# A change to a kernel

A Trainium2 kernel in raw Bass. Each change is traced through the code before it is run; then its result is given, and at the end why.

## The inputs

The reference program's inputs, by name, type and shape:

~~~text
x: float32 [3125, 256]
src: int32 [50000]
dst: int32 [50000]
edge_attr_16: float32 [50000, 16]
edge_type_3: int32 [50000]
node_type_6: int32 [3125]
L0_gnn_Wk: float32 [6, 256, 256]
L0_gnn_bk: float32 [6, 256]
L0_gnn_Wq: float32 [6, 256, 256]
L0_gnn_bq: float32 [6, 256]
L0_gnn_Wv: float32 [6, 256, 256]
L0_gnn_bv: float32 [6, 256]
L0_gnn_relation_pri: float32 [3, 8]
L0_gnn_Wa: float32 [3, 32, 32]
L0_gnn_Wm: float32 [3, 32, 32]
L0_gnn_ln_g: float32 [256]
L0_gnn_ln_b: float32 [256]
L0_mix_Wqkv: float32 [768, 256]
L0_mix_ln1_g: float32 [256]
L0_mix_ln1_b: float32 [256]
L0_mix_W1: float32 [256, 256]
L0_mix_b1: float32 [256]
L0_mix_W2: float32 [256, 256]
L0_mix_b2: float32 [256]
L0_mix_ln2_g: float32 [256]
L0_mix_ln2_b: float32 [256]
L0_ffn_attention_mask: float32 [8, 1, 1, 128]
L0_ffn_wr: float32 [256, 1]
L0_ffn_br: float32 [1]
L0_ffn_w1: float32 [256, 1024]
L0_ffn_b1: float32 [1024]
L0_ffn_w2: float32 [1024, 256]
L0_ffn_b2: float32 [256]
~~~

## The kernel

This version passes the check below. Parts that the changes do not touch are left out, as marked.

~~~python
from contextlib import ExitStack
import numpy as np
import concourse.bass as bass
import concourse.mybir as mybir
F32 = mybir.dt.float32
I32 = mybir.dt.int32
BF16 = mybir.dt.bfloat16
ALU = mybir.AluOpType
ACT = mybir.ActivationFunctionType
AX = mybir.AxisListType.X
ds = bass.ds
P = 128
N, D = 3125, 256
C = D // P
# ... lines 15 to 17 left out
NT = -(-N // P)
NP = NT * P
# ... lines 20 to 22 left out
EG = 4
BT = 2 * EG
NB = -(-E // (P * BT))
# ... lines 26 to 33 stand in the diff
KW = WN * ETY
NPASS = -(-N // (2 * WN))
ERAW = -(-ET // P)
UN, CG = 6, 3
# ... lines 38 to 43 stand in the diff
NCK = -(-NG // CG)
RW = 2 * WN
CR = CG * RW
HALF_AT = 5
H_OF = (2 * (HALF_AT + 1) * UN, NHG - 2 * (HALF_AT + 1) * UN)
H_AT = (0, H_OF[0])
HW = max(H_OF)
EARLY = 5
EARLY_AT = HALF_AT + 3
# ... lines 53 to 61 left out
EPS_LN, EPS_ATTN = 1e-5, 1e-6
# ... lines 63 to 69 left out
def build(nc, a, out):
    def scratch(name, shape, dt=F32):
        return nc.dram_tensor(name, shape, dt, kind="Internal").ap()
    kv_d = scratch("kv_scratch", (NP + NS * P, 2 * D))
# ... lines 74 to 79 stand in the diff
    x_d = a["x"]
    q_rows = q_d.rearrange("n (t d) -> (n t) d", d=D)
    with ExitStack() as ctx:
        def sb(name, shape, dt=F32):
            return ctx.enter_context(nc.sbuf_tensor(name, shape, dt))
        class Arena:
            def __init__(self, name, size):
                self.t, self.size, self.at = sb(name, [P, size]), size, 0
            def reset(self, at=0):
                self.at = at
            def take(self, *shape):
                n = int(np.prod(shape))
                v = self.t[:, self.at:self.at + n]
                self.at += n
                assert self.at <= self.size, self.at
                if len(shape) == 2:
                    return v.rearrange("p (a b) -> p a b", b=shape[1])
                if len(shape) == 3:
                    return v.rearrange("p (a b c) -> p a b c", b=shape[1], c=shape[2])
                if len(shape) == 4:
                    return v.rearrange("p (a b c d) -> p a b c d", b=shape[1], c=shape[2], d=shape[3])
                return v
        ident = sb("ident", [P, P])
        identb = sb("identb", [P, P], BF16)
# ... lines 104 to 109 stand in the diff
        wr = sb("wr", [P, D])
        br = sb("br", [P, 1])
        b1c = sb("b1c", [P, C])
# ... lines 113 to 118 left out
        nhalf = sb("nhalf", [P, NT])
# ... lines 120 to 134 left out
        tail_i = sb("tail_i", [P, 2], I32)
# ... lines 136 to 142 stand in the diff
        wall = big.take(NTY, C, 3 * D)
# ... lines 144 to 204 left out
# ... lines 205 to 219 stand in the diff
# ... lines 220 to 224 left out
        xr = edge.take(2, D)
        edge.reset()
        big.reset()
# ... lines 228 to 234 stand in the diff
        oneh = edge.take(RING, 2, P)
# ... lines 236 to 240 left out
# ... lines 241 to 246 stand in the diff
# ... lines 247 to 250 left out
        big.reset(kv_at + 2 * EG * 2 * D)
# ... lines 252 to 262 left out
# ... lines 263 to 268 stand in the diff
# ... lines 269 to 274 left out
# ... lines 275 to 280 stand in the diff
# ... lines 281 to 284 left out
# ... lines 285 to 292 stand in the diff
# ... lines 293 to 309 left out
        psum = ctx.enter_context(nc.psum_tensor("ps", [P, 8 * 512], F32))
        ps = [psum[:, i * 512:(i + 1) * 512] for i in range(8)]
        hslot = [psum[:, i * 1024:(i + 1) * 1024] for i in range(2)]
        stage_sems, stage_no, settled = [], [0], [None]
        def sem(name):
            stage_sems.append(nc.alloc_semaphore(name=f"s{stage_no[0]}_{name}"))
            return stage_sems[-1]
        def pair(name):
            return [sem(f"{name}0"), sem(f"{name}1")]
# ... lines 319 to 330 left out
            def at(self, d):
                j = self.k + d
                v = Tile(self.i + j // 2, j % 2, self.n)
                return None if isinstance(v.t, int) and not 0 <= v.t < self.n else v
# ... lines 335 to 337 left out
        def seen(eng, event, tile, unit=1):
            if tile is not None and isinstance(event, list):
                eng.wait_ge(event[tile.k], unit * (tile.i + 1))
            elif tile is not None:
                eng.wait_ge(event, tile.t + 1)
        def seen_all(eng, event, n, unit=1):
            seen(eng, event, Tile((n - 1) // 2, (n - 1) % 2, n), unit)
            seen(eng, event, Tile((n - 2) // 2, (n - 2) % 2, n), unit)
# ... lines 346 to 360 left out
        def at_least(eng, event, count):
            if count > 0:
                eng.wait_ge(event, count)
# ... lines 364 to 376 left out
        s_end, s_fresh = sem("tables_and_mix_stored"), sem("table_semaphores_cleared")
# ... lines 378 to 381 left out
        s_edges, s_types, s_x, s_w, s_wq, s_bd, s_vec = (sem(n) for n in (
# ... lines 383 to 390 left out
        s_var, s_rstd, s_pri = sem("variances"), sem("rstds"), sem("blocks_scaled")
# ... lines 392 to 397 left out
# ... lines 398 to 412 stand in the diff
        with nc.Block() as block:
            @block.sync
            def _(sp):
# ... lines 416 to 469 left out
                for t in range(ETY):
                    sp.dma_start(q_d[N:NP, t * D:(t + 1) * D], rows[LAST:P, NT - 1, :]).then_inc(s_padst, 16)
                def load_x(t):
                    if t is None:
                        return
                    seen(sp, m_out, t.at(-2))
                    n = P if t.t < NT - 1 else LAST
                    sp.dma_start(xr[0:n, t.k, :], x_d[t.t * P:t.t * P + n, :]).then_inc(m_xin[t.k], 16)
                def keep_mix(t):
# ... lines 479 to 484 stand in the diff
# ... lines 485 to 490 left out
# ... lines 491 to 496 stand in the diff
                seen_all(sp, g_qout, NS, 16)
                sp.sem_inc(s_end, 1)
            @block.gpsimd
            def _(pool):
# ... lines 501 to 504 left out
                pool.memset(rows[:, NT - 1, :], 0.0).then_inc(s_clear, 1)
# ... lines 506 to 575 left out
                def store_q(t):
                    if t is None:
                        return
# ... lines 579 to 608 stand in the diff
            def _(act):
# ... lines 610 to 616 left out
                def store_rows(t):
                    if t >= 0 and t % 5 == 4:
                        act.wait_ge(xn_done, t + 1)
                        act.dma_start(xn_d[(t - 4) * P:(t + 1) * P, :].rearrange("(t p) d -> p t d", p=P),
                                      rows[:, t - 4:t + 1, :]).then_inc(s_xnst, 16)
# ... lines 622 to 675 left out
                act.wait_ge(s_vec, 16 * N_VEC)
                def centre(t):
                    if t is None:
# ... lines 679 to 685 stand in the diff
                    if t is None:
                        return
                    seen(act, m_q, t)
                    seen(act, m_exp, t.at(-2))
                    act.activation(qmin[:, t.k, :], ps[2][:, 0:D], ACT.Relu, scale=-1.0).then_inc(m_min, 1)
                    seen(act, m_kf, t.at(-2))
                    seen(act, m_min, t)
                    act.activation(qexp[:, t.k, :], qmin[:, t.k, :], ACT.Exp, scale=-1.0).then_inc(m_exp, 1)
                def affine(t):
# ... lines 695 to 721 stand in the diff
            def _(pe):
                pe.wait_ge(s_const, 1)
                pe.wait_ge(s_tyf, 1)
                pe.transpose(ps[7][:, 0:NT], typ_t[0:NT, :], ident[0:NT, 0:NT]).then_inc(s_tyT, 1)
# ... lines 726 to 853 left out
                def mix_q(t):
# ... lines 855 to 861 left out
                    ins.then_inc(m_q, 1)
                def mix_t(t):
# ... lines 864 to 867 left out
                    seen(pe, m_kf, t)
                    seen(pe, m_tx, t.at(-1))
                    for ch in range(C):
# ... lines 871 to 907 stand in the diff
# ... lines 908 to 910 left out
# ... lines 911 to 920 stand in the diff
# ... lines 921 to 1027 left out
                def scaled_blocks():
                    dve.wait_ge(s_bias, 16 * N_BIAS)
# ... lines 1030 to 1036 stand in the diff
                            r = slice(hf * HP, (hf + 1) * HP)
# ... lines 1038 to 1042 left out
                    dve.sem_inc(s_pri, 1)
# ... lines 1044 to 1130 left out
                cm = Chain(dve, vmx)
# ... lines 1132 to 1138 left out
                def elu(t):
# ... lines 1140 to 1143 left out
                    dve.scalar_tensor_tensor(qf[:, t.k, :], ps[2][:, 0:D], 0.0, qexp[:, t.k, :], ALU.max, ALU.add
                                             ).then_inc(m_kf, 1)
                def attend(t):
# ... lines 1147 to 1153 left out
                    cm(dve.reciprocal(den[:, t.k, :], den[:, t.k, :]))
                    cm(dve.tensor_tensor(tx[:, t.k, :].rearrange("p (c h d) -> p c h d", c=C, d=DK),
                                         t3d[:, :, 0:P].rearrange("p c (h d) -> p c h d", d=DK),
                                         den[:, t.k, :].rearrange("p (c h d) -> p c h d", c=C, d=1).to_broadcast([P, C, 4, DK]),
                                         ALU.mult))
# ... lines 1159 to 1194 stand in the diff
            got = [sem(f"rows_in{k}") for k in range(RING)]
# ... lines 1196 to 1201 left out
            mk, mxd, mT, mr, mB, sbt, exd, zz, ws = (sem(n) for n in (
                "marked", "maxima", "maxima_turned", "maxima_known", "maxima_spread", "subtracted", "exponentials",
# ... lines 1204 to 1210 stand in the diff
                "fb_v_in", "fb_messages", "fb_sums", "fb_added", "fb_row_index", "fb_step", "fb_step_2", "fb_step_3"))
# ... lines 1212 to 1222 left out
            scr = ps[3][:, 0:2 * BT * H].rearrange("p (u k) -> p u k", u=2)
# ... lines 1224 to 1229 stand in the diff
                return eng.value_load(npass_i[0:1, 0:1], min_val=1, max_val=NPASS)
            @block.sync
            def _(sp):
# ... lines 1233 to 1238 left out
                def keys(b):
# ... lines 1240 to 1242 left out
                    at_least(sp, ab, 2 * (b - KRING) + 2)
                    rows_b = key_d[BT * b:BT * (b + 1), :].rearrange("(u h k) c -> h u (k c)", u=2, h=2)
# ... lines 1245 to 1250 stand in the diff
                q_window(1)
                keys(1)
                for b in range(1, NB):
# ... lines 1254 to 1261 stand in the diff
                        for hg in range(2):
# ... lines 1263 to 1268 left out
            def _(pool):
# ... lines 1270 to 1286 left out
                pool.wait_ge(yd, NG - RING)
                pool.sem_clear(range(table_sems[0].num, table_sems[-1].num + 1))
                pool.sem_inc(s_fresh, 1)
# ... lines 1290 to 1298 left out
# ... lines 1299 to 1304 stand in the diff
# ... lines 1305 to 1323 left out
            def _(act):
# ... lines 1325 to 1365 left out
                def keep_sums(g):
# ... lines 1367 to 1369 left out
# ... lines 1370 to 1381 stand in the diff
# ... lines 1382 to 1413 left out
# ... lines 1414 to 1419 stand in the diff
                        act.wait_ge(fb_b, 16 * 2 * BT * (b + 1))
                        settle(act)
                        act.dma_start(v_d[ds(b, 1), :, :].rearrange("b p (k d) -> p (b k) d", d=D),
                                      kv[:, 0:2, :, :].rearrange("p s k d -> p (s k) d")[:, :, D:2 * D]).then_inc(fb_d, 16)
# ... lines 1424 to 1429 left out
            def _(pe):
# ... lines 1431 to 1474 left out
                def turn_maxima(b):
# ... lines 1476 to 1479 left out
                    pe.transpose(ps[1][:, 0:P], mx[:, b % 2, :], ident[:, :]).then_inc(mT, 1)
# ... lines 1481 to 1487 left out
                def turn_bases(k):
                    pe.wait_ge(s_ed, 1 + k)
                    for part in range(2):
                        for o in range(2):
# ... lines 1492 to 1497 stand in the diff
# ... lines 1498 to 1502 left out
# ... lines 1503 to 1511 stand in the diff
# ... lines 1512 to 1538 left out
# ... lines 1539 to 1544 stand in the diff
                    pe.matmul(mB_ps, fb_mT[0:TH, :].to_broadcast([TH, P]), ident[0:TH, 0:TH],
# ... lines 1546 to 1563 left out
            def _(dve):
# ... lines 1565 to 1604 left out
                def subtract(b):
# ... lines 1606 to 1684 left out
                def search(chain, step, k):
# ... lines 1686 to 1691 left out
                    elif step < 4 + NT:
# ... lines 1693 to 1698 stand in the diff
# ... lines 1699 to 1703 left out
                    subtract(b - 1)
# ... lines 1705 to 1712 stand in the diff
# ... lines 1713 to 1716 left out
                subtract(NB - 2)
# ... lines 1718 to 1741 left out
# ... lines 1742 to 1747 stand in the diff
# ... lines 1748 to 1822 left out
# ... lines 1823 to 1837 stand in the diff
            ga_in, xn_in = ([sem(f"{n}{k}") for k in range(GR)] for n in ("agg_in", "xn_in"))
            ad, st3, v3, r3, g1, gs, st4, v4, r4, x3d, rwd, gt = (sem(n) for n in (
                "with_xn", "gnn_stats", "gnn_var", "gnn_rstd", "gained", "summed", "ffn_stats", "ffn_var", "ffn_rstd",
# ... lines 1841 to 1845 left out
            rows, cols = rows_c, cols_c
# ... lines 1847 to 1878 left out
            def _(sp):
                sp.wait_ge(s_fresh, 1)
                sp.wait_ge(s_zrow, 1)
                sp.wait_ge(ue, NG)
                def load_part(i):
# ... lines 1884 to 1890 stand in the diff
                    elif i < len(MIX_PARTS) + C + 2:
# ... lines 1892 to 1897 stand in the diff
# ... lines 1898 to 1901 left out
                def load_xn(t):
                    at_least(sp, ad, t - GR + 1)
                    sp.dma_start(xn[:, t % GR, :], xn_d[t * P:(t + 1) * P, :]).then_inc(xn_in[t % GR], 16)
                sp.dma_start(agg_d[0:P, :], zrow).then_inc(s_zst, 16)
# ... lines 1906 to 1911 stand in the diff
                    full = sum(1 for ck in range(ck0, chunks_through(k)) if chunk_groups(ck) == CG)
                    if full:
                        sp.dma_start(agg_d[W_AT + ck0 * CR:W_AT + (ck0 + full) * CR, :].rearrange("(c p) d -> p c d", p=CR),
                                     keep[0:CR, k % 2, 0:full, :]).then_inc(ck_st[k % 2], 16)
                    else:
                        n = chunk_groups(ck0) * RW
                        sp.dma_start(agg_d[W_AT + ck0 * CR:W_AT + ck0 * CR + n, :], keep[0:n, k % 2, 0, :]).then_inc(ck_st[k % 2], 16)
                    if k == HALF_AT + 1:
                        for i in range(2):
# ... lines 1921 to 1926 stand in the diff
                        store_totals(0, s_earlyst)
                        sp.wait_ge(sc_first, EARLY_AT)
                        sp.wait_ge(sc_second, EARLY_AT)
                        for t in range(GR):
                            load_xn(t)
                for i in range(2):
                    sp.wait_ge(ck_st[i], 16 * ((NU + 1 - i) // 2))
                load_heads(1)
# ... lines 1935 to 1942 left out
                for t in range(NT):
                    n = P if t < NT - 1 else LAST
                    sp.wait_ge(out_ok, t + 1)
                    sp.dma_start(out[t * P:t * P + n, :], rows[0:n, t, :]).then_inc(out_st, 16)
                sp.wait_ge(out_st, 16 * NT)
            @block.gpsimd
# ... lines 1949 to 1954 stand in the diff
# ... lines 1955 to 1977 left out
                def root(t, ready, mv, rs, done):
                    if not 0 <= t < NT:
                        return
                    pool.wait_ge(ready, t + 1)
                    pool.tensor_scalar(rs[:, t % 3, 1:2], mv[:, t % 3, 1:2], EPS_LN, None, ALU.add).then_inc(done, 1)
# ... lines 1983 to 1993 stand in the diff
                root(0, v4, mv4, rs4, r4)
                for i in range(2):
                    pool.wait_ge(ck_st[i], 16 * ((NU + 1 - i) // 2))
# ... lines 1997 to 2012 left out
            def _(act):
# ... lines 2014 to 2035 left out
                def gelu(p, q):
                    w = nodes_in(p)
                    at_least(act, y_in, period(p - 1)[0] if p else 0)
                    act.wait_ge(h_ps, p * NQ + q + 1)
                    for j in range(FS):
                        f = q * FS + j
                        ins = act.activation(fh[:, p % 2, f, 0:w], hslot[q % 2][:, j * GT * P:j * GT * P + w],
                                             ACT.Gelu_apprx_tanh, bias=fb1[:, f:f + 1])
                    ins.then_inc(hd, 1)
# ... lines 2045 to 2153 left out
            def _(dve):
# ... lines 2155 to 2167 left out
                def gnn_stats(i):
                    dve.wait_ge(ad, i + 1)
                    dve.bn_stats(sm3[:, i % 3, :], ga[:, i % GR, :]).then_inc(st3, 1)
                def gnn_var(i):
                    dve.wait_ge(st3, i + 1)
                    at_least(dve, r3, 2 * (i - 2))
                    dve.bn_aggr(mv3[:, i % 3, :], sm3[:, i % 3, :]).then_inc(v3, 1)
                def gained(i):
                    dve.wait_ge(v3, i + 1)
                    at_least(dve, rwd, i - 2)
# ... lines 2178 to 2183 stand in the diff
                                             ALU.add).then_inc(gs, 1)
                def ffn_stats(i):
                    dve.wait_ge(gs, i + 1)
                    dve.bn_stats(sm4[:, i % 3, :], gb[:, i % 3, :]).then_inc(st4, 1)
                def ffn_var(i):
                    dve.wait_ge(st4, i + 1)
                    at_least(dve, r4, 2 * (i - 2))
                    dve.bn_aggr(mv4[:, i % 3, :], sm4[:, i % 3, :]).then_inc(v4, 1)
# ... lines 2192 to 2242 left out
                for k in range(NU):
                    if k == 0 or (k + 1) * UN > NG - 4:
                        dve.wait_ge(ue, min(NG, max(NG - 4, (k + 1) * UN)))
                    at_least(dve, ck_ps, chunks_through(k - 2) if k > 1 else 0)
                    scale(dve, k, 0).then_inc(sc_first, 1)
                    scale(dve, k, 1).then_inc(sc_second, 1)
# ... lines 2249 to 2255 stand in the diff
                    normalise_pair(i)
# ... lines 2257 to 2359 left out
~~~

## The check

Each version is built for the chip and then run in the instruction-level simulator with its race detector on. The run must end, and the outputs must be finite and agree with the reference within bounds. A version can fail by a data race, a semaphore race, a deadlock, NaN or inf, wrong values, a read of memory that it has not written, or a refusal by the build. The simulator fills memory that was never written with NaN and refuses most reads of bytes that still belong to an earlier tile. The race detector takes semaphore waits and drains, with what follows from them, as order. Queue order serves between TensorE's matmuls and transposes, except in the row-tile case below; on another engine it does not order a compute instruction's write after an earlier compute instruction's read, whatever the distance. It also counts as data races, when nothing orders them, two engines on one PSUM bank and 32-partition quadrant, reads included; two matmuls from different row tiles of one tiling mode into one bank and quadrant; and two Pool instructions in which different Q7 cores both read or both write the same 16 partitions, the cores being counted from each operand's start partition. A wait on an engine's compute instruction covers its earlier compute instructions. Most reads of SBUF or PSUM bytes last written under another tensor's name are refused, padding included.

## Change 1, to the kernel above

~~~diff
--- before.py
+++ after.py
@@ -26,8 +26,8 @@
 ET = NB * BT
 NG = ET // EG
 NHG = 2 * NG
-RING = 7
-RING_BIG = RING - 1
+RING = 6
+RING_BIG = RING
 QRING = 4
 KRING = 2
 WN = 21
@@ -38,6 +38,7 @@
 MIX_PARTS = [(t, min(2, NT - t)) for t in range(0, NT, 2)]
 HP = P // 2
 SEARCH_AT = 6
+MIX_FROM = [8 + 3 * m // 2 for m in range(NT)]
 SEARCH_STEPS = 4 + NT + 4
 SELECT_STEPS = 1 + C + 1 + 4
 NU = -(-NG // UN)
@@ -74,6 +75,8 @@
     q_d = scratch("q_scratch", (NP + NS * P, ETY * D))
     xn_d = scratch("xn_scratch", (NP, D))
     mix_d = scratch("mix_scratch", (NP, D))
+    x1_d = scratch("mix_x1_scratch", (NT, P, D))
+    x2_d = scratch("mix_x2_scratch", (NP, D))
     agg_d = scratch("agg_scratch", (AR, D))
     v_d = scratch("edge_v_scratch", (NB, P, BT * D))
     key_d = scratch("key_scratch", (ET, P), BF16)
@@ -104,6 +107,8 @@
         ones = sb("ones", [P, P])
         wmix = sb("wmix", [P, 4 * C * D])
         wqT, w1T, w2T = (wmix[:, i * C * D:(i + 1) * C * D].rearrange("p (c o) -> p c o", c=C) for i in range(3))
+        x1e = wmix[:, 0:2 * D].rearrange("p (k d) -> p k d", d=D)
+        x2e = wmix[:, 3 * C * D:3 * C * D + 2 * D].rearrange("p (k d) -> p k d", d=D)
         vec_names = ["L0_gnn_ln_g", "L0_gnn_ln_b", "L0_mix_ln2_g", "L0_mix_ln2_b", "L0_mix_b2", "L0_ffn_b2",
                      "L0_mix_ln1_g", "L0_mix_ln1_b"]
         vecs = {n: sb("v_" + n, [P, D]) for n in vec_names}
@@ -136,7 +141,7 @@
         node_i3 = sb("node_i3", [P, NT], I32)
         step_f = sb("step_f", [P, NHG])
         big = Arena("big", NG * C * 2 * KW + RING_BIG * EG * 2 * D)
-        edge = Arena("edge", 7808)
+        edge = Arena("edge", 7992)
         rows_1 = big.take(NT, D + 1)
         rows = rows_1[:, :, 0:D]
         cols = big.take(C, NP)
@@ -205,15 +210,12 @@
         tx = big.take(2, D)
         xh = big.take(2, D)
         x1T = big.take(3, D)
-        hT = big.take(2, D)
         assert big.at <= rel_end
         big.reset(xs_at)
-        x2m = big.take(2, D)
         mo = big.take(2, D)
         den = big.take(2, H)
-        sts, mvs, rss = big.take(4, 6), big.take(4, 2), big.take(4, 2)
+        sts, mvs, rss = big.take(2, 6), big.take(2, 2), big.take(2, 2)
         nmr = big.take(2)
-        x1g = big.take(3, D)
         assert big.at <= mix_end
         tab_at = edge.at
         lane_of = edge.take(NT, P // 2).rearrange("p a b -> p (a b)").bitcast(BF16).rearrange("p (t m) -> p t m", m=P)
@@ -228,7 +230,7 @@
         ustore = big.take(NG, C, 2 * KW)
         kv_at = big.at
         kv = big.take(RING_BIG, EG, 2 * D)
-        kv_slots = [kv[:, s, :, :] for s in range(RING_BIG)] + [wmix[:, :].rearrange("p (k d) -> p k d", k=EG)]
+        kv_slots = [kv[:, s, :, :] for s in range(RING_BIG)]
         keyr = edge.take(KRING, P * 2).rearrange("p a b -> p (a b)").bitcast(BF16).rearrange("p (b u j) -> p b u j", u=2, j=2 * P)
         ohT = edge.take(2, 2 * P)
         dist = edge.take(2 * P)
@@ -241,6 +243,10 @@
         neg_key = edge.take(ET)
         iota_m, iota_mi = edge.take(64), edge.take(64).bitcast(I32)
         gap = edge.take(4, 64)
+        base_f = edge.take(NHG + 1)
+        hTe = edge.take(D)
+        x2s = edge.take(6)
+        assert edge.at <= NT * D + 32
         edge.reset()
         big.reset()
         fb_s = big.take(ET, H)
@@ -263,6 +269,7 @@
         fb_v = big.take(BT, D)
         fb_oh = big.take(BT, KW + 1)
         rows_c = edge.take(NT, D)
+        edge.take(32)
         selT = edge.take(C, ETY, P)
         sel96 = edge.take(TH)
         mneg = edge.take(1)
@@ -275,6 +282,7 @@
         node_f, last_f, cnt_f, is_head, no_row = (edge.take(NT) for _ in range(5))
         last_i, cnt_i = (edge.take(NT).bitcast(I32) for _ in range(2))
         junk = edge.take(NHG)
+        same_last = edge.take(NHG)
         edge.reset()
         big.reset(kv_at)
         fw1 = big.take(C, F)
@@ -285,8 +293,9 @@
         FSP_FREE = max(g for g in range(NG) if g % RING == (big.at - 1 - kv_at) // (EG * 2 * D)) + 1
         zrow = big.take(D)
         same_h = [vecs[name][0:HW, 0:NHG] for name in ("L0_mix_ln1_g", "L0_mix_ln1_b")]
-        same_t = [vecs[name][0:HW, 0:NHG] for name in ("L0_mix_ln2_g", "L0_mix_ln2_b")]
-        base_f = vecs["L0_mix_b2"][:, 0:NHG + 1]
+        x2v = vecs["L0_mix_ln1_g"][:, NHG:NHG + 2 * NT].rearrange("p (t k) -> p t k", k=2)
+        x2r = vecs["L0_mix_ln1_b"][:, NHG:NHG + NT]
+        same_t = [vecs["L0_mix_ln2_b"][0:HW, 0:NHG], same_last[0:HW, :]]
         heads, tails, total = wqT, w1T, w2T
         big.reset()
         cols_c = big.take(C, NP)
@@ -398,15 +407,15 @@
         g_T, g_Tc, g_w, g_kv, g_kvc, g_q, g_qc, g_qp, g_qpc = (
             sem(n) for n in ("g_T", "g_Tc", "g_weights", "g_kv", "g_kvc", "g_q", "g_qc", "g_qp", "g_qpc"))
         m_st = pair("mix_stored")
-        m_q, m_min, m_exp, m_kf, m_t, m_tx, m_r1, m_rs, m_xh, m_T, m_x1, m_h, m_g, m_y, m_c, m_r2, m_out = (
+        m_q, m_min, m_exp, m_kf, m_t, m_tx, m_r1, m_rs, m_xh, m_T, m_x1, m_out = (
             sem(n) for n in ("mix_q", "mix_min", "mix_exp", "mix_kf", "mix_t", "mix_tx", "mix_rstd_1", "mix_shift", "mix_xh",
-                             "mix_turned", "mix_x1", "mix_h", "mix_gelu", "mix_y", "mix_stats_2", "mix_rstd_2", "mix_out"))
+                             "mix_turned", "mix_x1", "mix_x_added"))
+        m_x1st = pair("mix_x1_stored")
         m_xin = pair("mix_x_in")
-        vmx, pmx, m_xg = sem("mix_step"), sem("mix_pool_step"), sem("mix_x1_gained")
+        vmx, pmx = sem("mix_step"), sem("mix_pool_step")
         N_VEC = 5
         mix_vecs = ["L0_mix_b2", "L0_mix_ln2_g", "L0_mix_ln2_b", "L0_gnn_ln_b"]
-        mix_vecs += [name for name in vec_names if name in ("L0_mix_ln1_g", "L0_mix_ln1_b")]
-        late_vecs = [name for name in vec_names if name not in mix_vecs]
+        late_vecs = [name for name in vec_names if name not in mix_vecs + ["L0_mix_ln1_g", "L0_mix_ln1_b"]]
         N_BIAS, N_LATE = 2 * NTY + len(mix_vecs) + 1, len(late_vecs) + 3
         PARTS, BY_DVE = (0, 5, 10, 15, NT), 10
         N_ROWS = 2 + len(vec_names) + 2
@@ -479,6 +488,8 @@
                     load_x(t.at(1))
                     seen(sp, m_out, t)
                     sp.dma_start(mix_d[t.t * P:(t.t + 1) * P, :], mo[:, t.k, :]).then_inc(m_st[t.k], 16)
+                    seen(sp, m_x1, t)
+                    sp.dma_start(x1_d[t.t, :, :], x1T[:, t.t % 3, :]).then_inc(m_x1st[t.k], 16)
                     if t.t == 2:
                         for name in late_vecs:
                             sp.dma_start(vecs[name][:, :], a[name].rearrange("(r d) -> r d", r=1).to_broadcast([P, D])
@@ -491,6 +502,7 @@
                 load_x(Tile(0, 0, NT))
                 flat(NT, keep_mix)
                 seen_all(sp, m_st, NT, 16)
+                seen_all(sp, m_x1st, NT, 16)
                 sp.wait_ge(s_late, 16 * N_LATE)
                 sp.wait_ge(s_padst, 16 * (ETY + ERAW))
                 sp.sem_inc(s_end, 1)
@@ -579,30 +591,20 @@
                     seen(pool, g_qpc, t)
                     pool.indirect_dma_start(q_d[:, :], where(t), tab_q[:, t.k, :], None).then_inc(g_qout[t.k], 16)
                 cm = Chain(pool, pmx)
-                def roots(t, ready, done, n):
+                def roots(t, ready, done):
                     if t is None:
                         return
                     seen(pool, ready, t)
-                    j = 2 * n + t.k
+                    j = t.k
                     cm(pool.tensor_scalar(rss[:, j, 1:2], mvs[:, j, 1:2], EPS_LN, None, ALU.add))
                     pool.tensor_tensor(rss[:, j, 0:1], rss[:, j, 1:2], nhalf[:, 0:1], ALU.pow).then_inc(done, 1)
-                def gained(t):
-                    if t is None:
-                        return
-                    if t.t == 0:
-                        pool.wait_ge(s_pri, 1)
-                    seen(pool, m_xh, t)
-                    seen(pool, m_c, t.at(-3))
-                    pool.tensor_tensor(x1g[:, t.t % 3, :], xh[:, t.k, :], vecs["L0_mix_ln1_g"][:, :], ALU.mult).then_inc(m_xg, 1)
                 load(Tile(0, 0, NS))
                 load(Tile(0, 1, NS))
                 for s in range(NS + 1):
                     t, m = Tile(s // 2, s % 2, NS), Tile(s // 2, s % 2, NT)
-                    roots(m.at(-5), m_c, m_r2, 1)
-                    gained(m.at(-2))
                     load(t.at(2))
                     store_kv(t.at(0))
-                    roots(m.at(-1), m_tx, m_r1, 0)
+                    roots(m.at(-1), m_tx, m_r1)
                     store_q(t.at(-1))
                 seen_all(pool, g_kvout, NS, 16)
             @block.scalar
@@ -679,7 +681,6 @@
                         return
                     seen(act, m_rs, t)
                     seen(act, m_T, t.at(-2))
-                    seen(act, m_xg, t.at(-2))
                     act.activation(xh[:, t.k, :], tx[:, t.k, :], ACT.Identity, bias=nmr[:, t.k:t.k + 1],
                                    scale=rss[:, t.k, 0:1]).then_inc(m_xh, 1)
                 def elu(t):
@@ -695,27 +696,17 @@
                     if t is None:
                         return
                     seen(act, m_T, t)
-                    seen(act, m_y, t.at(-3))
+                    seen(act, m_x1st, t.at(-3), 16)
                     for ch in range(C):
                         ins = act.activation(x1T[:, t.t % 3, ch * P:(ch + 1) * P], ps[6][:, ch * P:(ch + 1) * P], ACT.Identity,
                                              bias=ln1b[:, ch:ch + 1], scale=ln1g[:, ch:ch + 1])
                     ins.then_inc(m_x1, 1)
-                def gelu(t):
-                    if t is None:
-                        return
-                    seen(act, m_h, t)
-                    seen(act, m_y, t.at(-2))
-                    for j in range(C):
-                        ins = act.activation(hT[:, t.k, j * P:(j + 1) * P], ps[7][:, j * P:(j + 1) * P], ACT.Gelu,
-                                             bias=b1c[:, j:j + 1])
-                    ins.then_inc(m_g, 1)
                 for s in range(NS + 1):
                     t, m = Tile(s // 2, s % 2, NS), Tile(s // 2, s % 2, NT)
                     centre(m.at(-2))
                     elu(m.at(0))
                     affine(m.at(-2))
                     weights(t.at(1))
-                    gelu(m.at(-3))
                     turn_in(t.at(1))
                     q_out(t.at(-1))
             @block.tensor
@@ -871,37 +862,14 @@
                         ins = pe.matmul(ps[5][:, ch * 132:(ch + 1) * 132], qf[:, t.k, ch * P:(ch + 1) * P], kvd[:, ch, :],
                                         start=True, stop=True)
                     ins.then_inc(m_t, 1)
-                def mix_h(t):
-                    if t is None:
-                        return
-                    if t.t == 0:
-                        pe.wait_ge(s_vec, 16 * N_VEC)
-                    seen(pe, m_x1, t)
-                    seen(pe, m_g, t.at(-1))
-                    for o in range(C):
-                        for ch in range(C):
-                            ins = pe.matmul(ps[7][:, o * P:(o + 1) * P], w1T[:, ch, o * P:(o + 1) * P],
-                                            x1T[:, t.t % 3, ch * P:(ch + 1) * P], start=(ch == 0), stop=(ch == C - 1))
-                    ins.then_inc(m_h, 1)
                 def mix_turn(t):
                     if t is None:
                         return
                     seen(pe, m_xh, t)
                     seen(pe, m_x1, t.at(-1))
-                    seen(pe, m_c, t.at(-3))
                     for ch in range(C):
                         ins = pe.transpose(ps[6][:, ch * P:(ch + 1) * P], xh[:, t.k, ch * P:(ch + 1) * P], ident[:, :])
                     ins.then_inc(m_T, 1)
-                def mix_y(t):
-                    if t is None:
-                        return
-                    seen(pe, m_g, t)
-                    seen(pe, m_x1, t.at(2))
-                    seen(pe, m_c, t.at(-1))
-                    y_ps = ps[6][:, 0:D]
-                    pe.matmul(y_ps, hT[:, t.k, 0:P], w2T[:, 0, :], start=True, stop=False)
-                    ins = pe.matmul(y_ps, hT[:, t.k, P:2 * P], w2T[:, 1, :], start=False, stop=True)
-                    ins.then_inc(m_y, 1)
                 for s in range(NS + 1):
                     t, m = Tile(s // 2, s % 2, NS), Tile(s // 2, s % 2, NT)
                     mix_q(m.at(0))
@@ -911,10 +879,8 @@
                     mix_t(m.at(-1))
                     mix_turn(m.at(-2))
                     queries(t.at(0))
-                    mix_h(m.at(-3))
                     turn_in(t.at(1))
                     by_type(t.at(-1))
-                    mix_y(m.at(-4))
             @block.vector
             def _(dve):
                 c = Chain(dve, vc)
@@ -1030,7 +996,6 @@
                     dve.wait_ge(s_bd, 16 * (P // DK) * 2)
                     c(dve.tensor_tensor(vecs["L0_mix_ln2_b"][:, :], vecs["L0_mix_ln2_b"][:, :], vecs["L0_gnn_ln_b"][:, :],
                                         ALU.add))
-                    c(dve.tensor_tensor(vecs["L0_mix_b2"][:, :], vecs["L0_mix_b2"][:, :], vecs["L0_mix_ln1_b"][:, :], ALU.add))
                     c(dve.tensor_scalar(pri[:, :], pri[:, :], float(1.0 / np.sqrt(DK).astype(np.float32)), None, ALU.mult))
                     for ch in (1, 0):
                         for hf in range(2):
@@ -1159,36 +1124,19 @@
                     cm(dve.tensor_tensor(tx[:, t.k, :], tx[:, t.k, :], rows[:, t.t, :], ALU.add))
                     cm(dve.bn_stats(sts[:, t.k, :], tx[:, t.k, :]))
                     dve.bn_aggr(mvs[:, t.k, :], sts[:, t.k, :]).then_inc(m_tx, 1)
-                def residual(t):
+                def with_x(t):
                     if t is None:
                         return
-                    seen(dve, m_y, t)
-                    seen(dve, m_out, t.at(-2))
-                    seen(dve, m_xg, t)
-                    cm(dve.tensor_tensor(x2m[:, t.k, :], ps[6][:, 0:D], x1g[:, t.t % 3, :], ALU.add))
-                    cm(dve.tensor_tensor(x2m[:, t.k, :], x2m[:, t.k, :], vecs["L0_mix_b2"][:, :], ALU.add))
-                    cm(dve.bn_stats(sts[:, 2 + t.k, :], x2m[:, t.k, :]))
-                    dve.bn_aggr(mvs[:, 2 + t.k, :], sts[:, 2 + t.k, :]).then_inc(m_c, 1)
-                def finish(t):
-                    if t is None:
-                        return
-                    seen(dve, m_c, t)
-                    cm(dve.scalar_tensor_tensor(x2m[:, t.k, :], x2m[:, t.k, :], mvs[:, 2 + t.k, 0:1], vecs["L0_mix_ln2_g"][:, :],
-                                                ALU.subtract, ALU.mult))
                     seen(dve, m_xin, t, 16)
-                    cm(dve.tensor_tensor(xr[:, t.k, :], xr[:, t.k, :], vecs["L0_mix_ln2_b"][:, :], ALU.add))
-                    seen(dve, m_r2, t)
                     seen(dve, m_st, t.at(-2), 16)
-                    dve.scalar_tensor_tensor(mo[:, t.k, :], x2m[:, t.k, :], rss[:, 2 + t.k, 0:1], xr[:, t.k, :],
-                                             ALU.mult, ALU.add).then_inc(m_out, 1)
+                    dve.tensor_tensor(mo[:, t.k, :], xr[:, t.k, :], vecs["L0_mix_ln2_b"][:, :], ALU.add).then_inc(m_out, 1)
                 for s in range(NS + 1):
                     t, m = Tile(s // 2, s % 2, NS), Tile(s // 2, s % 2, NT)
-                    residual(m.at(-5))
                     ty = kv_out(t.at(0))
                     elu(m.at(0))
                     q_bias_in(t.at(0), ty)
                     attend(m.at(-1))
-                    finish(m.at(-5))
+                    with_x(m.at(-2))
                     shift(m.at(-1))
             table_sems = stage_sems[first_of_tables:]
             settled[0] = sem("settled_edges")
@@ -1204,7 +1152,14 @@
                 "totals", "weights"))
             s_ed, s_zk = sem("edge_consts"), sem("totals_kept")
             s_baseT = sem("bases_turned")
+            x1in, x2st = pair("x1_in"), pair("x2_stored")
+            hp, hk, yp, yr, ya, yv, yg = (sem(n) for n in (
+                "mix_h_ps", "mix_h_gelu", "mix_y_ps", "mix_y_row", "mix_y_stats", "mix_y_var", "mix_y_gained"))
             vd, pd = sem("edge_step"), sem("edge_pool_step")
+            assert [s.num for s in table_sems] == list(range(table_sems[0].num, table_sems[-1].num + 1))
+            for s in table_sems:
+                nc.release_semaphore(s)
+            stage_no[0] += 1
             fb_a, fb_b, fb_c, fb_d, fb_e, fb_f1, fb_g = (sem(n) for n in (
                 "fb_index", "fb_rows", "fb_scores", "fb_v_kept", "fb_maxima", "fb_spread", "fb_totals"))
             fb_h, fb_i, fb_j, fb_k, fb_l, fb_v1, fb_v2, fb_v3 = (sem(n) for n in (
@@ -1224,6 +1179,9 @@
             wgt = ps[3][:, 2 * BT * H:4 * BT * H].rearrange("p (u k) -> p u k", u=2)
             qr_ps = [psum[:, (4 + 2 * u) * 512:(6 + 2 * u) * 512] for u in range(2)]
             fac_ps = [ps[7][:, 0:ETY * NB], ps[0][:, 0:ETY * NB]]
+            h_ps_e, y_ps_e = ps[0][:, 0:D], ps[0][:, D:2 * D]
+            def mix_tiles(b, lag):
+                return [m for m in range(NT) if MIX_FROM[m] + lag == b]
             def in_range(g):
                 return 0 <= g < NG
             def passes_of(eng):
@@ -1245,6 +1203,12 @@
                     for hg in range(2):
                         sp.dma_start(keyr[64 * hg:64 * hg + 64, s, :, :], rows_b[hg:hg + 1, :, :].to_broadcast([64, 2, 2 * P])
                                      ).then_inc(kin[s], 16)
+                def load_x1(m):
+                    at_least(sp, yp, m - 1)
+                    sp.dma_start(x1e[:, m % 2, :], x1_d[m, :, :]).then_inc(x1in[m % 2], 16)
+                def store_x2(m):
+                    sp.wait_ge(yg, m + 1)
+                    sp.dma_start(x2_d[m * P:(m + 1) * P, :], x2e[:, m % 2, :]).then_inc(x2st[m % 2], 16)
                 sp.wait_ge(s_end, 2)
                 keys(0)
                 q_window(0)
@@ -1254,8 +1218,13 @@
                     keys(b + 1)
                     q_window(2 * b)
                     q_window(2 * b + 1)
+                    for m in mix_tiles(b, 2):
+                        load_x1(m)
+                    for m in mix_tiles(b, 4):
+                        store_x2(m)
                 n = passes_of(sp)
                 with sp.If(n > 1):
+                    sp.wait_ge(s_fresh, 1)
                     sp.wait_ge(fb_d, 16 * (NB + 1))
                     sp.wait_ge(fb_p, 1)
                     with sp.Fori(0, NPASS) as r:
@@ -1299,6 +1268,7 @@
                 assert c.n == SELECT_STEPS
                 n = passes_of(pool)
                 with pool.If(n > 1):
+                    pool.wait_ge(s_fresh, 1)
                     pool.wait_ge(fb_a, 1)
                     pool.iota(base_i[:, :], pattern=[[WN, NHG]], base=0, channel_multiplier=0)
                     pool.iota(fb_acc.bitcast(I32).rearrange("p a b -> p (a b)")[:, 0:KW + 1], pattern=[[1, KW + 1]], base=0,
@@ -1370,12 +1340,21 @@
                     act.activation(ustore[:, g, :, :].rearrange("p c (g k) -> p c g k", g=2),
                                    sums_of(g).rearrange("p (c g k) -> p c g k", c=C, g=2)[:, :, :, 0:KW], ACT.Copy
                                    ).then_inc(ue, 1)
+                def mix_gelu(m):
+                    act.wait_ge(hp, m + 1)
+                    at_least(act, yp, m)
+                    for j in range(C):
+                        ins = act.activation(hTe[:, j * P:(j + 1) * P], h_ps_e[:, j * P:(j + 1) * P], ACT.Gelu,
+                                             bias=b1c[:, j:j + 1])
+                    ins.then_inc(hk, 1)
                 act.wait_ge(s_end, 2)
                 distances(0)
                 for b in range(-1, NB - 1):
                     keep_sums(2 * b - 4)
                     if b >= 0:
                         distances(2 * b + 2)
+                    for m in mix_tiles(b, 1):
+                        mix_gelu(m)
                     keep_rows(2 * b - 3)
                     exponentials(b - 1)
                     onehots(2 * b)
@@ -1414,6 +1393,7 @@
                 keep_sums(NG - 1)
                 n = passes_of(act)
                 with act.If(n > 1):
+                    act.wait_ge(s_fresh, 1)
                     act.wait_ge(s_zk, 1)
                     act.sem_inc(fb_d, 16)
                     with act.Fori(0, NB) as b:
@@ -1492,6 +1472,23 @@
                             ins = pe.matmul(ps[0][0:HW, 2 * o + part:2 * o + part + 1],
                                             base_f[0:1, H_AT[part] + o:H_AT[part] + o + HW], ones[0:1, 0:1], start=True, stop=True)
                     ins.then_inc(s_baseT, 1)
+                def mix_h(m):
+                    pe.wait_ge(x1in[m % 2], 16 * (m // 2 + 1))
+                    at_least(pe, yr, m)
+                    for o in range(C):
+                        for ch in range(C):
+                            ins = pe.matmul(h_ps_e[:, o * P:(o + 1) * P], w1T[:, ch, o * P:(o + 1) * P],
+                                            x1e[:, m % 2, ch * P:(ch + 1) * P], start=(ch == 0), stop=(ch == C - 1))
+                    ins.then_inc(hp, 1)
+                def mix_y(m):
+                    pe.wait_ge(hk, m + 1)
+                    for ch in range(C):
+                        pe.matmul(y_ps_e, hTe[:, ch * P:(ch + 1) * P], w2T[:, ch, :], start=(ch == 0), stop=False)
+                    for ch in range(C):
+                        ins = pe.matmul(y_ps_e[:, ch * P:(ch + 1) * P], x1e[:, m % 2, ch * P:(ch + 1) * P], ident[:, :],
+                                        start=False, stop=(ch == C - 1))
+                    ins.then_inc(yp, 1)
+                pe.wait_ge(s_vec, 16 * N_VEC)
                 pe.wait_ge(s_end, 2)
                 pe.wait_ge(s_ed, 1)
                 for b in range(-1, NB - 1):
@@ -1503,9 +1500,13 @@
                     window_sums(2 * b - 3)
                     spread_maxima(b - 1)
                     turn_sums(2 * b - 3)
+                    for m in mix_tiles(b, 1):
+                        mix_y(m)
                     totals(b - 1)
                     target_rows(2 * b + 2)
                     window_sums(2 * b - 2)
+                    for m in mix_tiles(b, 0):
+                        mix_h(m)
                 target_rows(NG - 1)
                 turn_sums(NG - 6)
                 turn_maxima(NB - 2)
@@ -1539,6 +1540,7 @@
                 turn_sums(NG - 1)
                 n = passes_of(pe)
                 with pe.If(n > 1):
+                    pe.wait_ge(s_fresh, 1)
                     pe.wait_ge(fb_e, 1)
                     pe.transpose(ps[1][:, 0:P], mx[:, 0, :], ident[:, :]).then_inc(fb_e, 1)
                     pe.wait_ge(fb_e, 3)
@@ -1693,6 +1695,20 @@
                         last_base(chain, step - 4)
                     elif step < SEARCH_STEPS:
                         node_rows(chain, step - 4 - NT)
+                def mix_row(m):
+                    dve.wait_ge(yp, m + 1)
+                    at_least(dve, x2st[m % 2], 16 * (m // 2))
+                    dve.tensor_tensor(x2e[:, m % 2, :], y_ps_e, vecs["L0_mix_b2"][:, :], ALU.add).then_inc(yr, 1)
+                def mix_stats(m):
+                    dve.wait_ge(yr, m + 1)
+                    dve.bn_stats(x2s, x2e[:, m % 2, :]).then_inc(ya, 1)
+                def mix_var(m):
+                    dve.wait_ge(ya, m + 1)
+                    dve.bn_aggr(x2v[:, m, :], x2s).then_inc(yv, 1)
+                def mix_gain(m):
+                    dve.wait_ge(yv, m + 1)
+                    dve.scalar_tensor_tensor(x2e[:, m % 2, :], x2e[:, m % 2, :], x2v[:, m, 0:1], vecs["L0_mix_ln2_g"][:, :],
+                                             ALU.subtract, ALU.mult).then_inc(yg, 1)
                 first_index(c)
                 float_bases(c)
                 for b in range(NB - 1):
@@ -1705,8 +1721,15 @@
                     head_sums(2 * b + 1)
                     weights(b - 1)
                     mark(b)
+                    for m in mix_tiles(b, 1):
+                        mix_row(m)
                     messages(2 * b - 2)
+                    for m in mix_tiles(b, 1):
+                        mix_stats(m)
                     messages(2 * b - 1)
+                    for m in mix_tiles(b, 1):
+                        mix_var(m)
+                        mix_gain(m)
                     if b >= SEARCH_AT:
                         search(c, b - SEARCH_AT, 1)
                 products(NG - 2)
@@ -1742,6 +1765,7 @@
                 factors(c, 1)
                 n = passes_of(dve)
                 with dve.If(n > 1):
+                    dve.wait_ge(s_fresh, 1)
                     dve.wait_ge(s_zk, 1 + C)
                     dve.wait_ge(ue, NG)
                     c1, c2, cw = Chain(dve, fb_v1), Chain(dve, fb_v2), Chain(dve, fb_f2)
@@ -1823,15 +1847,13 @@
                     negate_maximum(c1)
                     factors(c1, 2)
                     dve.wait_ge(s_zk, 1 + 2 * C)
-            assert [s.num for s in table_sems] == list(range(table_sems[0].num, table_sems[-1].num + 1))
-            for s in table_sems:
-                nc.release_semaphore(s)
-            stage_no[0] += 1
             vc, pc = sem("vector_step"), sem("pool_step")
             s_zrow, s_zst = sem("zero_row"), sem("zero_row_stored")
             sc_first, sc_second, ck_ps, ck_kept = (sem(n) for n in (
                 "scaled_first", "scaled_second", "rows_ps", "rows_kept"))
-            ck_st, mix_in = pair("rows_stored"), sem("mix_in")
+            ck_st, mix_in = pair("rows_stored"), [sem(f"x_rows_in{j}") for j in range(3)]
+            x2in, x2g, rp = pair("x2_in"), sem("x2_scaled"), sem("rows_prepared")
+            s_x2r = sem("x2_rstds")
             s_fw, s_head, s_tails = sem("ffn_weights_in"), pair("heads_in"), pair("tails_in")
             s_total, s_totalk, s_totalst = pair("totals_ps"), pair("totals_kept"), sem("totals_stored")
             s_earlyst = sem("early_totals_stored")
@@ -1884,7 +1906,7 @@
                     if i < len(MIX_PARTS):
                         t, n = MIX_PARTS[i]
                         sp.dma_start(rows[:, t:t + n, :], mix_d[t * P:(t + n) * P, :].rearrange("(t p) d -> p t d", p=P)
-                                     ).then_inc(mix_in, 16)
+                                     ).then_inc(mix_in[i % 3], 16)
                     elif i < len(MIX_PARTS) + C:
                         ch = i - len(MIX_PARTS)
                         sp.dma_start(fw1[:, ch, :], a["L0_ffn_w1"][ch * P:(ch + 1) * P, :]).then_inc(s_fw, 16)
@@ -1892,6 +1914,11 @@
                         j = (i - len(MIX_PARTS) - C) * FS
                         sp.dma_start(fw2[:, j:j + FS, :], a["L0_ffn_w2"][j * P:(j + FS) * P, :].rearrange("(j p) d -> p j d", p=P)
                                      ).then_inc(s_fw, 16)
+                def load_x2(t):
+                    if t >= NT:
+                        return
+                    at_least(sp, rp, t - 1)
+                    sp.dma_start(x2e[:, t % 2, :], x2_d[t * P:(t + 1) * P, :]).then_inc(x2in[t % 2], 16)
                 def load_heads(part):
                     at = W_AT + H_AT[part] * WN
                     sp.dma_start(heads[0:H_OF[part], part, :],
@@ -1906,6 +1933,10 @@
                 sp.dma_start(agg_d[P:W_AT, :], zrow[0:W_AT - P, :]).then_inc(s_zst, 16)
                 load_part(0)
                 load_part(1)
+                for i in range(2):
+                    sp.wait_ge(x2st[i], 16 * ((NT + 1 - i) // 2))
+                load_x2(0)
+                load_x2(1)
                 for k in range(NU):
                     sp.wait_ge(ck_kept, chunks_through(k))
                     ck0 = k * (UN // CG)
@@ -1921,6 +1952,8 @@
                             sp.wait_ge(ck_st[i], 16 * ((HALF_AT + 2 - i) // 2))
                         load_heads(0)
                     load_part(k + 2)
+                    load_x2(2 * k + 2)
+                    load_x2(2 * k + 3)
                     if k == EARLY_AT:
                         sp.wait_ge(s_zst, 32)
                         sp.wait_ge(s_totalk[0], 1)
@@ -1949,6 +1982,22 @@
             def _(pool):
                 c = Chain(pool, pc)
                 pool.wait_ge(s_fresh, 1)
+                def prepare_row(t):
+                    if t >= NT:
+                        return
+                    pool.wait_ge(x2in[t % 2], 16 * (t // 2 + 1))
+                    x2 = x2e[:, t % 2, :]
+                    pool.tensor_scalar(x2, x2, x2r[:, t:t + 1], None, ALU.mult).then_inc(x2g, 1)
+                    pool.wait_ge(mix_in[t // 2 % 3], 16 * (t // 6 + 1))
+                    pool.wait_ge(x2g, t + 1)
+                    pool.tensor_tensor(rows[:, t, :], rows[:, t, :], x2, ALU.add).then_inc(rp, 1)
+                pool.wait_ge(yv, NT)
+                pool.tensor_scalar(x2v[:, :, 1], x2v[:, :, 1], EPS_LN, None, ALU.add).then_inc(s_x2r, 1)
+                pool.wait_ge(s_x2r, 1)
+                pool.tensor_tensor(x2r, x2v[:, :, 1], nhalf[:, :], ALU.pow).then_inc(s_x2r, 1)
+                pool.wait_ge(s_x2r, 2)
+                for t in range(2 * (HALF_AT + 1)):
+                    prepare_row(t)
                 pool.wait_ge(s_zst, 32)
                 for i in range(2):
                     pool.wait_ge(ck_st[i], 16 * ((HALF_AT + 2 - i) // 2))
@@ -1983,11 +2032,15 @@
                     pool.wait_ge(done, 2 * t + 1)
                     pool.tensor_tensor(rs[:, t % 3, 0:1], rs[:, t % 3, 1:2], nhalf[:, 0:1], ALU.pow).then_inc(done, 1)
                 load_tails(0)
+                for t in range(2 * (HALF_AT + 1), 2 * EARLY_AT):
+                    prepare_row(t)
                 pool.wait_ge(sc_first, EARLY_AT)
                 pool.wait_ge(sc_second, EARLY_AT)
                 pool.wait_ge(s_earlyst, 16)
                 for t in range(EARLY):
                     gather(t)
+                for t in range(2 * EARLY_AT, NT):
+                    prepare_row(t)
                 root(0, v3, mv3, rs3, r3)
                 root(1, v3, mv3, rs3, r3)
                 root(2, v3, mv3, rs3, r3)
@@ -2178,6 +2231,7 @@
                     dve.scalar_tensor_tensor(gb[:, i % 3, :], ga[:, i % GR, :], mv3[:, i % 3, 0:1], vecs["L0_gnn_ln_g"][:, :],
                                              ALU.subtract, ALU.mult).then_inc(g1, 1)
                 def with_rows(i):
+                    dve.wait_ge(rp, i + 1)
                     dve.wait_ge(r3, 2 * i + 2)
                     dve.wait_ge(g1, i + 1)
                     dve.scalar_tensor_tensor(gb[:, i % 3, :], gb[:, i % 3, :], rs3[:, i % 3, 0:1], rows[:, i, :], ALU.mult,
@@ -2249,7 +2303,6 @@
                     if k in STATS_AT:
                         stats_of(k - STATS_AT[0])
                         gained(k - STATS_AT[0])
-                dve.wait_ge(mix_in, 16 * len(MIX_PARTS))
                 first_three()
                 n = 0
                 for i in range(3, NT, 2):
~~~

### Trace

1. The hunks, in order.
 - Constants: `RING` 7 to 6, `RING_BIG` stays 6; `MIX_FROM` is new.
 - DRAM scratch `x1_d`, `x2_d`. SBUF views `x1e` (wmix 0:512, over `wqT`) and `x2e` (wmix fourth quarter).
 - `edge` 7808 to 7992; table-stage `hT`, `x2m`, `x1g` go, `sts/mvs/rss` halve; `kv_slots` loses wmix.
 - `base_f`, `hTe`, `x2s` enter `edge`; a 32 pad follows `rows_c`; `same_last` is added; `x2v`, `x2r` sit in the ln1 vectors.
 - Semaphores `m_h, m_g, m_y, m_c, m_r2, m_xg` go; `m_x1st` comes; vector lists change.
 - Table stage: x1 is stored, and the MLP, `gained`, `residual`, `finish` go; `with_x` writes `mo`.
 - Edge stage: `x1in, x2st, hp, hk, yp, yr, ya, yv, yg`; table semaphores are released earlier; `s_fresh` waits enter each fallback; loads, gelu, `mix_h`, `mix_y` and row statistics run on bank 0.
 - Last stage: `mix_in` becomes three semaphores; `load_x2` on SP, `prepare_row` on Pool, and `rp` in `with_rows`.

2. Table stage. `affine(t)` writes `x1T[:, t.t % 3, :]` after `seen(act, m_x1st, t.at(-3), 16)`, and SP stores that slot after `seen(sp, m_x1, t)`. For t=3 the wait is the store of t=0, so the slot is free. `mix_turn` loses its `m_c` wait; bank 6 reads by ACT remain covered by `seen(pe, m_x1, t.at(-1))`, and `y_ps` no longer uses bank 6. `centre` loses `m_xg`, whose only reader of `xh`, `gained`, is removed. `with_x` overwrites `mo` after `m_st` of t-2, and SP reloads `xr` after `m_out` of t-2. These close.

3. Edge matmuls. Does the identity addition keep the residual right? `x1e` has features on partitions and nodes on the free axis; `pe.matmul(y_ps_e[:, ch*P...], x1e chunk, ident)` gives nodes by features with `start=False`. The one `start=True` covers all 256 columns, and by the Trainium skill's PSUM page later matmuls without the flag add where the bit is set. x1 holds the ln1 bias already, so dropping `ln1_b` from `b2` agrees. `h_ps_e` and `y_ps_e` share bank 0; the next `mix_h(m)` waits `yr >= m`, after DVE's read, and `mix_y` waits `hk`, after ACT's read. Closed for these accesses. The other bank 0 users lie partly in left-out lines.

4. Edge rings. `load_x1(m)` waits `yp >= m-1`, so slot m%2 was consumed by `mix_y(m-2)`. `mix_row(m)` waits `x2st[m%2] >= 16*(m//2)`: m=2 needs 16, the store of m=0. `MIX_FROM` runs 8, 9, 11, 12, ..., 44. Tile 0: `mix_h` at PE b=8, gelu, `mix_y` and `mix_row` at b=9. `mix_y(0)` stands before `window_sums(2*b-2)`, and `mix_row` before `messages(2*b-2)`, so the two do not wait crosswise. SP's `load_x1(0)` at b=10 follows `keys(11)`, which needs `ab >= 20`; the lines that raise `ab` are left out. No fault shows.

5. Released semaphores. The `fb_*` semaphores may now take table numbers. Pool clears them and then increments `s_fresh`; every fallback body begins with a wait `s_fresh, 1`, and Pool clears in its own order before its body. The assertion on contiguous numbers moved up with the release. Closed on the printed lines.

6. `base_f` and `hTe` lie under `rows_c`. SP writes rows only after `sp.wait_ge(ue, NG)`, which follows the last `turn_sums`; the hidden call positions of `turn_bases` decide the rest. `x2v` occupies columns from NHG on, beside `same_h` at 0:NHG, so they are disjoint.

7. Last stage, three `mix_in` semaphores: can part i+3's increments satisfy the wait for part i? Part k+2 is issued at trip k, after `load_x2(2*k+1)` of the trip before waited `rp >= 2k`. Its predecessor on the semaphore is part k-1, tiles 2k-2 and 2k-1, both prepared by then. At k=1, part 3 follows `rp >= 2`. `prepare_row` waits `16*(t//6+1)`; t=24 is part 12, semaphore 0, count 80. Consistent. `x2in` is safe too: `load_x2(t)` waits `rp >= t-1`, so tile t-2 has been used.

8. Does SP's wait on `rp` fit Pool's order? At trip k SP requires `rp >= 2k+1` for `load_x2(2*k+2)` and `rp >= 2k+2` for `load_x2(2*k+3)`. `HALF_AT`=5, `EARLY_AT`=8, NT=25.
 - Pool first runs t in `range(2 * (HALF_AT + 1))`, t=0..11, so `rp` reaches 12. SP at k=5 asks 11 and 12: met.
 - Pool then waits for the stores of k=0..5 (48 on each `ck_st`), which SP issued already. After `load_tails(0)` it runs t=12..15 and `rp` reaches 16.
 - SP at k=6 asks 13 and 14; x2 tiles 12 and 13 were issued at k=5: met. At k=7 it asks 15 and 16: met.
 - SP at k=8 calls `load_x2(18)`, which is `at_least(sp, rp, 17)`. Tile 18 is below NT, so the wait is real.

9. Who makes `rp` 17? Only `prepare_row(16)`, in `for t in range(2 * EARLY_AT, NT)`. On Pool this loop comes after `pool.wait_ge(s_earlyst, 16)` and the gathers. The printed increment of `s_earlyst` is SP's `store_totals(0, s_earlyst)`, inside `if k == EARLY_AT:`. That block stands after `load_x2(2 * k + 2)` and `load_x2(2 * k + 3)` in the same trip.
 So SP at k=8 waits for `rp >= 17`, and Pool with `rp`=16 waits for the store that SP has not issued. Each waits on the other, whatever the timing.

10. Could another path break the cycle? Pool's lines from `load_tails(0)` to the final `prepare_row` loop are printed without a gap, and `rp` is incremented nowhere else in the printed code. The semaphore's name and its sole passed use tie `s_earlyst` to that SP call. The loop does reach k=8: `EARLY_AT` is a trip the passing code needs for its early gathers. DVE's `with_rows` waits `rp, i + 1` too, so it would stall behind the same point.

11. Weighing. Steps 2 to 7 find no fault in the printed lines, with some hidden neighbours left unsettled. Steps 8 to 10 give a cycle between SP and Pool in the last stage that holds on every schedule. The forecast is a deadlock at trip k=8.

Verdict before the run: it deadlocks (chance of passing: 3 in 100).

### Result

The version deadlocked.

~~~text
DeadlockException: Deadlock detected!
simulate(): machine quiescent with 6 timeline(s) still parked — deadlock:
  Core 0: PL waits for SP, SP waits for PL.
  The program has branches, so an instruction said to be still to come may never run.
  Core 0: PL is stuck at I-17582 (RegisterMove, just before kernel.py:2024): s2_early_totals_stored (Sem143) is 0 and must be >= 16. SP I-17342 (DMACopy, kernel.py:1928) would add 16, but comes 3 instructions after I-17337, where SP is stuck.
  Core 0: SP is stuck at I-17337 (DMACopy, kernel.py:1921): s2_rows_prepared (Sem131) is 16 and must be >= 17. PL I-17600 (TensorTensor, kernel.py:1993) would add 1, but comes 12 instructions after I-17582, where PL is stuck; 8 more instructions would add to it.
  Core 0: PE is stuck at I-18488 (EventSemaphore, just before kernel.py:2130): s2_rows_kept (Sem122) is 22 and must be >= 23. ACT I-18008 (Activation, kernel.py:2072) would add 1, but ACT is stuck at it; 10 more instructions would add to it.
  Core 0: ACT is stuck at I-18008 (Activation, kernel.py:2072): s2_rows_stored1 (Sem124) is 64 and must be >= 80. SP I-17354 (DMACopy, kernel.py:1945) would add 16, but comes 13 instructions after I-17337, where SP is stuck; 3 more instructions would add to it.
  Core 0: DVE is stuck at I-19246 (EventSemaphore, just before kernel.py:2220): s2_agg_in0 (Sem144) is 0 and must be >= 16. PL I-17583 (DMACopy, kernel.py:2024) would add 16, but comes 1 instruction after I-17582, where PL is stuck; 3 more instructions would add to it.
~~~

## Trying a fix

Step 9's cycle: SP stuck at line 1921, `s2_rows_prepared` 16 of 17; PL before line 2024, `s2_early_totals_stored` 0 of 16. Trip 8 needs `rp` 17 and 18 before Pool's early wait. Extending the middle loop supplies both and keeps SP's prefetch order.

~~~diff
--- before.py
+++ after.py
@@ -2033,5 +2033,5 @@
                     pool.tensor_tensor(rs[:, t % 3, 0:1], rs[:, t % 3, 1:2], nhalf[:, 0:1], ALU.pow).then_inc(done, 1)
                 load_tails(0)
-                for t in range(2 * (HALF_AT + 1), 2 * EARLY_AT):
+                for t in range(2 * (HALF_AT + 1), 2 * (EARLY_AT + 1)):
                     prepare_row(t)
                 pool.wait_ge(sc_first, EARLY_AT)
@@ -2040,5 +2040,5 @@
                 for t in range(EARLY):
                     gather(t)
-                for t in range(2 * EARLY_AT, NT):
+                for t in range(2 * (EARLY_AT + 1), NT):
                     prepare_row(t)
                 root(0, v3, mv3, rs3, r3)
~~~

Rows 16 and 17 need x2 tiles issued at trip 7 and part 8 issued at trip 6, so `rp` reaches 18 before Pool waits for `s_earlyst`. SP then passes both loads at trip 8 and stores the totals. Row 18 onward follows the early gathers, with its inputs already issued. No space or count changes. The remaining risk is a second fault in the left-out tail, which the run had not reached; a pass is likely. Chance of passing: 80 in 100.

The patched version passed the check.

The run confirms that the cycle is gone and nothing it hid fails the check; it was not run on a chip. The patch cures the fault. Pool's early gathers now queue behind rows 16 and 17. The forecast's "with its inputs already issued" holds only for rows 18 and 19: `load_x2(20)` waits for `rp` 19, so later rows' x2 loads come from later trips.

## Why change 1 failed

Each engine meets its own waits in program order; the code shows that order on both sides. Before the change there was neither `rp` nor `load_x2`, so SP reached `store_totals(0, s_earlyst)` without asking Pool for prepared rows. A chip would hang too (not run); the Trainium skill's page on debugging hangs lists unsatisfiable semaphore waits as a cause.

The trace in hindsight. The forecast before the first run was right, by the real cause; steps 8 and 9 decided it. The eight further increments that the message counts are tiles 17 to 24.

Step 10 gives a wrong reason in a side remark, that the wait on `rp` in `with_rows` would stall DVE. DVE does stall, but not by that wait: with `rp` at 16, `with_rows(0)` needs only 1. The message has DVE parked at `s2_agg_in0`, 0 against 16, waiting for Pool's gather.

Step 1 is loose where it puts the loads and the row statistics on bank 0: the loads fill `x1e`, and `mix_stats` reads `x2e`. Of the new edge work only `mix_h`, `mix_gelu`, `mix_y` and `mix_row` touch the bank. The forecast does not rest on it.

Steps 3, 4 and 6 left doubts to left-out lines: bank 0's other users, what raises `ab`, and where `turn_bases` is called. The patched version keeps all of that code and passed, so the check raised nothing there.

To carry over. When a change adds a wait on another engine's progress, compare the count it needs with what the other engine can reach before a wait that only this engine's later instructions can meet, directly or through a third engine. In a loop, do so at each trip, and look at what stands later in the same trip.
